# A change to a kernel

A Trainium2 kernel in raw Bass. Each change is traced through the code before it is run; then its result is given, and at the end why.

## The inputs

The reference program's inputs, by name, type and shape:

~~~text
x: float32 [4, 256, 48, 48]
L0_conv_w1: float32 [128, 256, 7, 7]
L0_conv_b1: float32 [128]
L0_conv_w2: float32 [49, 128, 1, 1]
L0_conv_b2: float32 [49]
L0_conv_bn_gamma: float32 [49]
L0_conv_bn_beta: float32 [49]
L0_conv_bn_mean: float32 [49]
L0_conv_bn_var: float32 [49]
L0_ffn_Wr: float32 [256, 8]
L0_ffn_br: float32 [8]
L0_ffn_W1: float32 [8, 256, 512]
L0_ffn_b1: float32 [8, 512]
L0_ffn_W2: float32 [8, 512, 256]
L0_ffn_b2: float32 [8, 256]
L0_ffn_gamma: float32 [256]
L0_ffn_beta: float32 [256]
~~~

## The kernel

This version passes the check below. Parts that the changes do not touch are left out, as marked.

~~~python
from contextlib import ExitStack
import concourse.bass as bass
from concourse import mybir
from concourse.bass import ds
ALU = mybir.AluOpType
ACT = mybir.ActivationFunctionType
F32 = mybir.dt.float32
F32R = mybir.dt.float32r
F16 = mybir.dt.float16
BF16 = mybir.dt.bfloat16
U32 = mybir.dt.uint32
AX = mybir.AxisListType
P = 128
B, C, HH, WW = 4, 256, 48, 48
KS = 7
ROWS = [3, 0, 1, 2, 4, 5, 6]
TAPS = KS * KS
SIDE = HH // 2
IMGS = B * 4
PIX = SIDE * SIDE
N = IMGS * PIX
SB = N // B
CC = C // P
CMID = 128
TR = 4
TT = TR * SIDE
NT = SIDE // TR
# ... lines 28 to 36 stand in the diff
V_TURNS = CC * NT // 2
OG = 16
W_HOMES = 6
UC, VC = 2 * OG * NP, 2 * VCOLS
W_IN_V = 4
DATA_BITS, TAP_BITS = 11, 14
ATT_SCALE = 1024.0
EPAD = 66
# ... lines 45 to 52 stand in the diff
CENTRE = TAPS // 2
BN_STEPS = 6
THIRDS = (0, 64, 96)
SIG_STEPS = 7
EXPERTS = 8
UNITS_1, UNITS = EXPERTS + 1, 2 * EXPERTS + 1
STAGES, UNITS_SLOT = 3, {0: 1, 1: 2, 2: 2, 3: 2, 4: 2, 5: 2, 6: 2, 7: 2, 8: 2}
NORM_AT, MAPS_AT = 5, 8
SUMS_AT = 448
class Steps:
    def __init__(self, eng, sem, run, per, first=0):
        self.eng, self.sem, self.base, self.n = eng, sem, run * per, first
    def did(self, ins):
        self.n += 1
        ins.then_inc(self.sem, 1)
    def settle(self):
        after(self.eng, self.sem, self.base + self.n)
    def at(self, n):
        assert self.n == n, (self.n, n)
# ... lines 72 to 86 left out
def toom_tables():
    import numpy as np
    data, taps, back = np.zeros((NP, NP)), np.zeros((NP, KS)), np.zeros(NP)
    for k in range(NP):
        roots = [p for j, p in enumerate(POINTS) if j != k]
        poly = np.poly(roots)[::-1]
        data[k, :len(poly)] = poly
        if k < NP - 1:
            norm = np.prod([POINTS[k] - p for p in roots])
            taps[k] = [POINTS[k] ** j for j in range(KS)]
# ... lines 97 to 103 left out
        back[k] = 1.0 / (norm * by_data * by_taps)
    return data, taps, back
def data_table():
# ... lines 107 to 109 left out
    for tile in range(TILES):
        for q in range(NP):
            w = MO * tile + q - KS // 2
# ... lines 113 to 126 left out
TB = BROWS * SIDE
NB = -(-SIDE // BROWS)
# ... lines 129 to 151 left out
MAP = NB * TB
# ... lines 153 to 162 left out
def mix_phase(nc, xt, w1g, b1, w2, b2, bn_gamma, bn_beta, bn_mean, bn_var, ident_d, spread_d, data_d, tap_d, xs_d, attn_d, ln_d, t_d, stat_d,
# ... lines 164 to 169 left out
    MAGS_THEN = (1, 3)
    V_LATE = U_PAIR - V_TURNS
    V_SLOTS = V_TURNS * BI // 2
    LN_PARTS, NORM_PARTS = {1: 0, 2: 1, 3: 2}, {0: 0, 2: 1, 4: 2}
    XHI_AT, SPREAD_AT, BN_AT, LN_BACK_AT = 5, 4, 4, 5
    XBUFS = 3
    POOL_SET = 3
    BACK = [float(v) for v in toom_tables()[2]]
    with ExitStack() as ctx:
        def sb(name, shape, dt):
            return ctx.enter_context(nc.sbuf_tensor(name, shape, dt))
        def ps(name, shape):
            return ctx.enter_context(nc.psum_tensor(name, shape, F32))
        def sem(name):
            return ctx.enter_context(nc.semaphore(name))
        U = sb("U", [P, NP, 2, PIECES, CMID], F16)
# ... lines 186 to 192 stand in the diff
        stage = [xs_all[:, k * 4 * C * 2:(k + 1) * 4 * C * 2].bitcast(F32) for k in range(STAGES)]
        spare = sb("spare", [1, 1], F32)
        Td = sb("Td", [TT, 2, VCOLS], F16)
        st = sb("st", [TT, 2, NT, 6], F32)
        mv = sb("mv", [TT, 2, NT, 2], F32)
        ve = sb("ve", [TT, 2, NT], F32)
        nmean = sb("nmean1", [TT, IMGS, NT], F32)
        sized = sb("sized", [TT, IMGS, NT], F32)
        sizes_all = sb("sizes", [P, IMGS, NT], F32)
        sizes = sizes_all[0:TT]
        bsplit = sizes_all[:, :, :].rearrange("p n t -> p (n t)")[:, 0:TAPS]
        order = sb("order", [TT, TT], F32)
        shift = sb("shift1", [TT, 2, NT], F32)
        rstd = sb("rstd", [TT, 2, NT], F32)
        mhalf = sb("mhalf", [TT, NT], F32)
        mx = sb("mx", [TT, BI, NT], F32)
        sm = sb("sm", [TT, BI, NT], F32)
        w2s = E[0:TAPS, 0, 0:CMID]
        w2T = sb("w2T", [CMID, TAPS], F32)
        bnp = sb("bnp", [TAPS, 8], F32)
        bias_rows = sb("bias_rows", [P, NT, TAPS], BF16)
        bias_ones = sb("bias_ones", [P, TT], BF16)
        ones = sb("ones", [P, P], F32)
        b1s = sb("b1s", [CMID, 1], F32)
        mags = sb("mags", [OG * KS, OGS], F32)
# ... lines 218 to 227 stand in the diff
        at += 2 * TB
        ln_short = work[0:IMGS, at:at + 2 * TL].rearrange("p (w x) -> p w x", w=2)
        at += 2 * TL
        lnT = work[0:TB, at:at + 2 * NB * IMGS].rearrange("p (w x) -> p w x", w=2)
        Uf = U[:, :, :, :, :].rearrange("p k a z n -> p (k a z n)")
        Vf = [V[:, s].rearrange("p b k c i n -> p (b k c i n)") for s in range(2)]
        xf = xall[:, :, :, :].rearrange("p s t c -> p (s t c)").bitcast(F16)
        UP = 2 * PIECES * CMID
        def spread_part(flat, at, d, imgs):
            nb, cols = (NB, TB) if d == 0 else (NB - 1, R * SIDE if d < 0 else TB)
            end = at + imgs * nb * cols
            return flat[0:TB, at:end].rearrange("p (n t o) -> p n t o", n=imgs, t=nb), end
        G_COLS = (GW * (len(EDGE) + 1) + 7) // 8 * 8
        G = Uf[:, 0:GW * (len(EDGE) + 1)].rearrange("p (v x) -> p v x", x=GW)
        A, ends = [{}, {}], {2: G_COLS}
        for g, (_, imgs, _) in enumerate(GROUPS):
# ... lines 244 to 249 left out
        aT = [xf[:, 0:EARLY * MAP].rearrange("p (i x) -> p i x", i=EARLY),
              Uf[:, ends[2]:ends[2] + BI * MAP].rearrange("p (i x) -> p i x", i=BI)]
        at = ends[2] + BI * MAP
# ... lines 253 to 264 left out
        at = 2 * NB * IMGS
# ... lines 266 to 270 left out
        pM = ps("pM", [P, 3, 512])
# ... lines 272 to 304 left out
        m_ready = sem("m_ready")
        m_copied = sem("m_copied")
        y_step = sem("y_step")
# ... lines 308 to 363 left out
        def items_of(slots, key, first):
            if key not in slots:
                return range(0)
            at = first + sum(v for k, v in slots.items() if k < key)
# ... lines 368 to 383 left out
        w_homes = ([V[:, 1].rearrange("p b k c i n -> p (b k c i n)").bitcast(F32)[
                       0:OG * KS, g * KS * C:(g + 1) * KS * C] for g in range(W_IN_V)]
                   + [work[0:OG * KS, g * KS * C:(g + 1) * KS * C] for g in range(W_HOMES - W_IN_V)])
        wst = [w_homes[g % W_HOMES] for g in range(OGS)]
        at = (W_HOMES - W_IN_V) * KS * C
        Gs = work[0:OG * KS, at:at + UC].rearrange("p (a n) -> p a n", a=2)
        Gt = work[0:OG * KS, at + UC:at + UC + NP * OG]
        dg = work[0:OG * KS, at + UC + NP * OG:at + UC + NP * OG + 2 * OG * KS].rearrange("p (a n) -> p a n", a=2)
        spots = U[:, :, :, :, CMID - 2 * OG:CMID].bitcast(F32).rearrange("p k a z n -> p (k a z) n")
        def u_out(a, u):
            pair, piece = u // U_PAIR, 2 * (u % U_PAIR)
            return U[:, :, a, piece:piece + 2, 2 * pair * OG:2 * (pair + 1) * OG].rearrange("p k z n -> p z k n")
        def u_in(u):
            banks = pA if u % 2 else pM[:, 0:2]
            return banks[:, :, 0:UC].rearrange("p z (k n) -> p z k n", n=2 * OG)
        def v_place(m):
            n, j = m // V_TURNS, m % V_TURNS
            return n, j // (V_TURNS // CC), j % (V_TURNS // CC)
        def v_out(hl, m):
            n, c, g = v_place(m)
# ... lines 404 to 411 stand in the diff
            return (b + 1) * SM_ALL if b < B - 2 else sm_base(b) + SM_EACH * (i + 1)
        def sm_base(b):
            return min(b, B - 2) * SM_ALL + max(b - B + 2, 0) * BI * SM_EACH
        def l_bank(b, i):
            return pV[:, 0, :] if b == B - 1 and i % 2 == 0 else pL
        def a_bank(b, i, h):
            if b < B - 1:
                return pA[:, h, :]
            return (pL, pV[:, 0, :])[h] if i == 2 else (pA[:, 0, :], pV[:, 1, :])[h]
        def map_of(n, hl):
            if n < FILED:
                return aTs[:, n % 2, hl, :]
            g = 0 if n < EARLY else 1
            return aT[g][hl * LO:hl * LO + TAPS, n - GROUPS[g][0], :]
        def map_parts(b, i):
            if b < B - 1:
                return 1, [(slice(0, PIX), pA[0:TAPS, :, 0:PIX // 2])]
            return 2, [(slice(h * PIX // 2, (h + 1) * PIX // 2), a_bank(b, i, h)[0:TAPS, 0:PIX // 2]) for h in range(2)]
# ... lines 430 to 449 left out
        def _(sp):
# ... lines 451 to 460 left out
            def store_attn(n):
                sp.wait_ge(alo_ready, 2 * (n + 1))
                sp.dma_start(attn_d[:, :, n * MAP:(n + 1) * MAP], aTs[:, n % 2]).then_inc(at_stored[n % 2], 16)
# ... lines 464 to 493 left out
            def load_back(n):
                if n >= XB:
                    sp.wait_ge(o_ready, T_SUMS * (n - XB + 1))
                else:
                    sp.wait_ge(m_ready, NP * (B - 1) + X_FREE[n])
# ... lines 499 to 518 left out
            for hl in range(2):
                sp.dma_start(aT[0][hl * LO:hl * LO + TAPS, 0:FILED, :],
# ... lines 521 to 526 left out
            sp.wait_ge(m_ready, NP * (B - 1) + G_FREE)
# ... lines 528 to 552 left out
        def _(pool):
            nc.gpsimd.memset(mhalf[:, :], -0.5).then_inc(set_up, 1)
            nc.gpsimd.memset(ones[:, :], 1.0).then_inc(set_up, 1)
            nc.gpsimd.memset(E[:, :, NT * TAPS:], 0.0).then_inc(set_up, 1)
            pool.wait_ge(set_up, POOL_SET)
            def rsqrt(n):
# ... lines 559 to 568 left out
                nc.gpsimd.tensor_tensor(sized[:, n], sized[:, n], ones[0:TT, 0:NT], ALU.add).then_inc(size_step, 1)
# ... lines 570 to 574 left out
            nc.gpsimd.tensor_tensor(bnp[:, 6:7], bnp[:, 5:6], mhalf[0:TAPS, 0:1], ALU.pow).then_inc(bn_rstd, 1)
            for n in range(3, IMGS):
                rsqrt(n)
                if n == BI:
                    pool.wait_ge(u_turned, U_TURNS)
                    pool.wait_ge(size_step, 2 * (n + 1))
                    nc.gpsimd.memset(aTs[:, :, :, PIX:MAP], 0.0).then_inc(map_pads, 1)
            def scale(n):
# ... lines 583 to 594 left out
            pool.wait_ge(m_ready, NP * (B - 1) + A_FREE)
# ... lines 596 to 600 left out
            pool.wait_ge(m_ready, NP * (B - 1) + NP - 2)
            nc.gpsimd.memset(mhalf2, -0.5).then_inc(set_up2, 1)
            pool.wait_ge(m_ready, NP * B)
# ... lines 604 to 606 left out
            for n in range(IMGS):
                scale(n)
        @block.scalar
        def _(act):
            def normalise_x(n, strips=range(NT)):
                act.wait_ge(rstd_step, 2 * (n + 1))
                for t in strips:
                    last = nc.scalar.activation(xa[:, n % XBUFS, t, :], xa[:, n % XBUFS, t, :], ACT.Identity,
                                                bias=shift[:, n % 2, t:t + 1], scale=rstd[:, n % 2, t:t + 1])
                if NT - 1 in strips:
                    last.then_inc(xn_ready, 1)
            def magnitude(g):
                act.wait_ge(w_loaded[g], 16)
                if g > 0:
                    act.wait_ge(mag_ready, g)
                nc.scalar.activation(spots[0:OG * KS, 0:KS * C // OG, :], wst[g].rearrange("p (r n) -> p r n", n=OG), ACT.Abs,
                                     accum_out=mags[:, g:g + 1]).then_inc(mag_ready, 1)
            def v_high(m):
                b = m // (BI * V_TURNS)
                act.wait_ge(v_turned, m + 1)
                if b >= 2:
                    act.wait_ge(m_ready, NP * (b - 1))
                nc.scalar.copy(v_out(0, m), v_in(m)).then_inc(vhi_ready, 1)
            def u_high(u):
# ... lines 631 to 643 stand in the diff
                nc.scalar.activation(k, k, ACT.Relu, bias=b1s[:, 0:1], scale=back_w[:, 0:1]).then_inc(k1_ready, 1)
            def exp(b, i):
                act.wait_ge(sm_step, shifted(b, i))
                nc.scalar.activation(E[:, i, 0:NT * TAPS], E[:, i, 0:NT * TAPS], ACT.Exp).then_inc(exp_ready, 1)
            def a_high(b, i):
                n = BI * b + i
                if n == 0:
                    act.wait_ge(map_pads, 1)
                if n < FILED and n >= 2:
                    act.wait_ge(at_stored[n % 2], 16 * (n // 2))
                if n >= FILED:
                    act.wait_ge(maps_cleared, 1 if n < EARLY else 2)
                parts, found = map_parts(b, i)
                for h, (part, bank) in enumerate(found):
                    act.wait_ge(aT_ready, 2 * n + (h + 1) * 2 // parts)
                    nc.scalar.copy(map_to(n, 0, part, parts), bank).then_inc(ahi_ready, 2 // parts)
# ... lines 660 to 665 left out
            def evict(n):
                if n == 0:
                    act.wait_ge(ln_ready, 2)
                    act.wait_ge(m_ready, NP * B)
# ... lines 670 to 676 left out
                for t in range(NB):
# ... lines 678 to 680 left out
                    nc.scalar.activation(ts_[n % TSB][0:rows, t, :], pM[0:rows, (T_SUMS * n + t // 2) % OBANKS, t % 2 * C:(t % 2 + 1) * C],
                                         ACT.Identity, bias=lnT[0:rows, 1, at:at + 1], scale=lnT[0:rows, 0, at:at + 1]).then_inc(t_made, 1)
            def spread_high(items):
                for u in items:
                    act.wait_ge(spread, u + 1)
                    if u == 0:
                        act.wait_ge(m_ready, NP * (B - 1))
                        act.wait_ge(a_zeroed, 2)
                    if u == NE:
                        act.wait_ge(m_ready, NP * B)
# ... lines 691 to 695 left out
            for pair in range(PAIRS_OG):
                for j in range(U_PAIR):
# ... lines 698 to 702 left out
                    if j in MAGS_THEN and pair + 1 < PAIRS_OG:
                        magnitude(2 * (pair + 1) + MAGS_THEN.index(j))
                    if j in NORM_PARTS:
                        normalise_x(pair + 1, third(NORM_PARTS[j]))
                    if j == XHI_AT:
                        x_high(pair + 1)
            for b in range(B):
                for k in range(NP):
                    m = V_TURNS * BI * (b + 1) + 2 * k
                    turns = b < B - 1 and k < V_SLOTS
                    if turns:
                        v_high(m)
                    if b == 0 and k == 1:
                        act.wait_ge(w2_turned, 2)
                        nc.scalar.copy(w2T[:, :], pL[:, 0:TAPS]).then_inc(w2_ready, 1)
                    if k in SPLIT_SLOT and BI * (b + 1) + SPLIT_SLOT[k] < IMGS:
                        x_high(BI * (b + 1) + SPLIT_SLOT[k])
                    if 0 < b < B - 1 and MAPS_AT < k <= MAPS_AT + BI:
                        a_high(b - 1, k - MAPS_AT - 1)
# ... lines 722 to 729 stand in the diff
                        v_high(m + 1)
                    if b > 0 and 1 <= k <= BI:
                        exp(b - 1, k - 1)
                    if b == B - 1:
                        if 2 <= k < 2 + BI:
                            a_high(b - 1, k - 2)
                        spread_high(early_items(k, 0))
                        if k < NP - 1:
                            spread_high(early_items(k, 1))
            spread_high(early_items(NP - 1, 1))
            for i in range(BI):
                relu(B - 1, i)
            for n in range(IMGS):
                evict(n)
                spread_high(late_items(n))
                if n in TURN_AT:
# ... lines 746 to 749 left out
        def _(dve):
            tt, stt = nc.vector.tensor_tensor, nc.vector.scalar_tensor_tensor
            Et = E[:, :, 0:NT * TAPS].rearrange("p i (t k) -> p i t k", k=TAPS)
            def ln_stats(n, strips):
                s = Steps(dve, ln_step, n, LN_STEPS, strips[0])
# ... lines 755 to 757 left out
            def ln(n, strips=range(NT)):
                i = n % 2
                ln_stats(n, strips)
                s = Steps(dve, ln_step, n, LN_STEPS, NT)
# ... lines 762 to 767 left out
                s.did(nc.vector.tensor_scalar(ve[:, i, :], mv[:, i, :, 1], 1e-6, None, ALU.add))
# ... lines 769 to 783 left out
            def tap_scale(pair):
                s = Steps(dve, sig_step, pair, SIG_STEPS)
                t, mine = sg[:, pair], slice(2 * pair * OG, 2 * (pair + 1) * OG)
                dve.wait_ge(bound_ready, pair + 1)
                s.did(nc.vector.tensor_reduce(t[:, 0:1], pM[:, 2, 0:2 * OG * KS], AX.X, ALU.max))
                s.settle()
                s.did(nc.vector.tensor_scalar(t[:, 0:1], t[:, 0:1], 2.0 ** -100, 2.0 ** 100, ALU.max, ALU.min))
                s.settle()
                s.did(nc.vector.tensor_scalar(t[:, 1:2].bitcast(U32), t[:, 0:1].bitcast(U32), 0x7F800000, None,
                                              ALU.bitwise_and))
                s.settle()
                s.did(nc.vector.tensor_scalar(t[:, 2:3], t[:, 1:2], 2.0 ** -TAP_BITS, None, ALU.mult))
                s.settle()
                s.did(nc.vector.reciprocal(t[:, 3:4], t[:, 2:3]))
                s.settle()
                if pair == 0:
                    dve.wait_ge(tap_loaded, 16)
                if pair >= 2:
                    dve.wait_ge(u_turned, U_PAIR * (pair - 1))
                s.did(nc.vector.tensor_scalar(Gs[:, pair % 2, :], Gt, t[0:OG * KS, 3:4], None, ALU.mult))
                s.did(nc.vector.tensor_copy(back_w[mine, :], t[mine, 2:3]))
                s.at(SIG_STEPS)
# ... lines 806 to 836 stand in the diff
                L = l_bank(b, i)[0:TT, 0:NT * TAPS].rearrange("p (t k) -> p t k", t=NT)
                dve.wait_ge(logits_ready, BI * b + i + 1)
                s.did(nc.vector.tensor_reduce(mx[:, i, :], L, AX.X, ALU.max))
                s.settle()
                s.did(nc.vector.tensor_scalar(mx[:, i, :], mx[:, i, :], 0.0, None, ALU.max))
                s.settle()
                after(dve, aT_ready, 2 * (BI * (b - 1) + i + 1))
                s.did(stt(Et[:, i], L, 0.0, mx[:, i, :, None].broadcast_to([TT, NT, TAPS]),
                          ALU.max, ALU.subtract))
                s.at(shifted(b, i))
            def normalise(b, i, imgs=1):
                n, these = BI * b + i, slice(i, i + imgs)
                s = Steps(dve, sm_step, 0, 0, normed(b, i) - NORM_EACH)
                largest_, total, e, size = mx[:, these, :], sm[:, these, :], Et[:, these], sizes[:, n:n + imgs, :]
                dve.wait_ge(sizes_ready, min(b + 1, B - 1))
                dve.wait_ge(exp_ready, n + imgs)
                s.did(nc.vector.reciprocal(largest_, size))
                s.did(nc.vector.tensor_reduce(total, e, AX.X, ALU.add))
                s.settle()
                s.did(stt(total, total, 1.0 / ATT_SCALE, size, ALU.mult, ALU.mult))
                s.settle()
                s.did(nc.vector.reciprocal(total, total))
                s.settle()
                s.did(tt(e, e, total[:, :, :, None].broadcast_to([TT, imgs, NT, TAPS]), ALU.mult))
                s.settle()
                centre = e[:, :, :, CENTRE]
                s.did(stt(centre, largest_, -ATT_SCALE, centre, ALU.mult, ALU.add))
                s.settle()
                s.did(nc.vector.tensor_scalar(centre, centre, ATT_SCALE, None, ALU.add))
# ... lines 866 to 876 left out
            def statistics(n):
                s = Steps(dve, t_step, n, T_STEPS)
# ... lines 879 to 888 left out
                s.did(nc.vector.tensor_scalar(ve2[:, :], mv2[:, :, 1], 1e-5, None, ALU.add))
# ... lines 890 to 893 left out
            def accumulate(n):
                b, i = n // BI, n % BI
                s = Steps(dve, acc_step, added(n), NB)
                s.settle()
                dve.wait_ge(rstd_step2, 2 * n + 1)
                if n == ADDED * BI:
                    dve.wait_ge(m_ready, NP * B)
                for t in range(NB):
# ... lines 902 to 907 left out
                    else:
                        s.did(stt(to, t_, r, to, ALU.mult, ALU.add))
# ... lines 910 to 924 left out
            def take_ln_back():
                dve.wait_ge(ln_back, 1)
                back = pV[:, 1, 0:2 * NB * IMGS].rearrange("p (w x) -> p w x", w=2)
                whole = (NB - 1) * IMGS
                nc.vector.tensor_copy(lnT[0:TL], back[0:TL]).then_inc(ln_ready, 1)
                nc.vector.tensor_copy(lnT[TL:TB, :, 0:whole], back[TL:TB, :, 0:whole]).then_inc(ln_ready, 1)
# ... lines 931 to 935 left out
            def spread_low(items):
                for u in items:
                    dve.wait_ge(ahi_spread, u + 1)
                    nc.vector.tensor_tensor(spread_to(1, u), spread_from(u), spread_to(0, u),
                                            ALU.subtract).then_inc(alo_spread, 1)
            def split_bias():
                s = Steps(dve, bias_split, 0, 1)
                dve.wait_ge(w2_turned, 2)
                dve.wait_ge(w2_ready, 1)
                found = pL[:, P:P + TAPS]
                s.did(nc.vector.memset(bias_ones[0:64], 1.0 / 64))
                s.did(nc.vector.memset(bias_ones[64:P], 1.0 / 32))
                for k, first in enumerate(THIRDS):
                    rows = slice(first, P)
                    part = (found if k == 0 else bsplit)[rows]
                    s.did(nc.vector.tensor_copy(bias_rows[rows], part[:, None, :].broadcast_to([P - first, NT, TAPS])))
# ... lines 952 to 956 left out
            def bn_scales():
                s = Steps(dve, bn_step, 0, BN_STEPS, 2)
# ... lines 959 to 962 left out
                s.did(stt(bnp[:, 0:1], bnp[:, 0:1], bnp[:, 7:8], bnp[:, 2:3], ALU.mult, ALU.add))
                s.settle()
                s.did(nc.vector.tensor_scalar(w2T[0:TAPS, :], ident[0:TAPS, 0:TAPS], bnp[:, 0:1], None, ALU.mult))
# ... lines 966 to 970 left out
            for pair in range(PAIRS_OG):
                for j in range(U_PAIR):
# ... lines 973 to 986 left out
                    if pair == 0 and j == 2:
                        dve.wait_ge(par_loaded, 16 * 7)
                        s = Steps(dve, bn_step, 0, BN_STEPS)
                        s.did(nc.vector.tensor_scalar(bnp[:, 5:6], bnp[:, 4:5], 1e-5, None, ALU.add))
# ... lines 991 to 994 left out
            for b in range(B):
                for k in range(NP):
# ... lines 997 to 1002 left out
                    if 0 < b < B - 1 and MAPS_AT < k <= MAPS_AT + BI:
                        a_low(b - 1, k - MAPS_AT - 1)
                    if k == 0 and b > 0:
                        y_end(b - 1, 1)
                    if b == 0 and k == 2:
                        split_bias()
                    if b == 0 and k == 1:
                        nc.vector.tensor_copy(order[:, :].rearrange("p (r o t) -> p r o t", r=TR, o=MO),
                                              ident[0:TT, 0:TT].rearrange("p (r t o) -> p r o t", r=TR, o=MO)).then_inc(order_made, 1)
                    if b > 0 and k == 0:
                        take_sizes(b)
                    if b == B - 1 and k == 0:
                        take_ln()
                    if b == B - 1 and k == LN_BACK_AT:
                        take_ln_back()
# ... lines 1018 to 1025 stand in the diff
                        shift_logits(b - 1, k - 1)
                    if 0 < b < B - 1 and k == NORM_AT:
                        normalise(b - 1, 0, BI)
                    if LN_SLOT.get(k) is not None and BI * (b + 1) + LN_SLOT[k] < IMGS:
                        ln(BI * (b + 1) + LN_SLOT[k])
                    if turns:
                        v_low(m + 1)
                    if b == B - 1:
                        if 1 <= k <= BI:
# ... lines 1035 to 1042 stand in the diff
                        for u in range(first, first + UNITS_SLOT.get(k, 0)) if b == B - 1 else ():
                            take_unit(u)
            y_end(B - 1, 1)
            spread_low(early_items(NP - 1, 1))
            nc.vector.memset(mv2[96:TB, NB - 1, :], 0.0).then_inc(pads_set, 1)
            dve.wait_ge(pads_set, 1)
            for n in range(IMGS):
                if 1 <= n <= BI:
                    normalise(B - 1, n - 1)
                statistics(n)
                spread_low(late_items(n))
                if n in TURN_AT:
                    a_low(B - 1, TURN_AT[n])
                if n < BI:
                    shift_logits(B - 1, n)
                if n in STATS_AT:
# ... lines 1059 to 1067 left out
            nc.vector.tensor_reduce(means[:, :, 0:ADDED], summed[:, :, 0:ADDED], AX.X, ALU.add).then_inc(mean_step, 1)
            nc.vector.tensor_copy(means[:, :, ADDED:B - 1], summed[:, :, ADDED:B - 1, 0]).then_inc(mean_step, 1)
            nc.vector.tensor_reduce(means[:, :, B - 1], summed[:, :, B - 1, 0:BI:BY_PE % BI], AX.X, ALU.add).then_inc(mean_step, 1)
            nc.vector.tensor_reduce(shifts, pC[:, SHIFTS:SHIFTS + NB * IMGS].rearrange("p (b x) -> p b x", b=B),
                                    AX.X, ALU.add).then_inc(mean_step, 1)
# ... lines 1073 to 1075 left out
            nc.vector.tensor_tensor(means, means, shifts[:, None, :].broadcast_to([P, CC, B]),
                                    ALU.add).then_inc(mean_step, 1)
# ... lines 1078 to 1082 left out
        def _(pe):
# ... lines 1084 to 1097 left out
                if u % U_PAIR == 0:
                    pe.wait_ge(sig_step, SIG_STEPS * (pair + 1))
                if u >= 2:
                    pe.wait_ge(u_ready, u - 1)
                for z in range(2):
                    piece = 2 * (u % U_PAIR) + z
                    c, row = piece // KS, ROWS[piece % KS]
                    for a in range(2):
                        last = nc.tensor.matmul(u_in(u)[:, z, :, a * OG:(a + 1) * OG],
                                                wst[2 * pair + a][:, row * C + c * P:row * C + (c + 1) * P],
                                                Gs[:, pair % 2, :], start=True, stop=True)
                last.then_inc(u_turned, 1)
            def bound(pair):
                pe.wait_ge(mags_spread, 2 * (pair + 1))
                nc.tensor.matmul(pM[:, 2, 0:2 * OG * KS], ones[0:OG * KS, :], dg[:, :, :].rearrange("p a n -> p (a n)"),
                                 start=True, stop=True).then_inc(bound_ready, 1)
# ... lines 1114 to 1138 stand in the diff
                                       piece == PIECES - 1 and hi_u == 1)
                if c == CC - 1:
                    last.then_inc(m_ready, 1)
            def logits(b, i):
                pe.wait_ge(k1_ready, BI * b + i + 1)
                if i == 0 and b < B - 1:
                    pe.wait_ge(sizes_ready, b + 1)
                if i == 0 and b > 0:
                    pe.wait_ge(sm_step, shifted(b - 1, BI - 1))
                elif i > 0 and b < B - 1:
                    pe.wait_ge(sm_step, shifted(b, i - 1))
                elif i > 1:
                    pe.wait_ge(sm_step, shifted(b, i - 2))
                L = l_bank(b, i)[0:TT, 0:NT * TAPS]
                nc.tensor.matmul(L, bias_ones[:, :], bias_rows[:, :, :].rearrange("p t k -> p (t k)"),
                                 start=True, stop=False)
                for t in range(NT):
                    at = i * PIX + t * TT
                    last = nc.tensor.matmul(L[:, t * TAPS:(t + 1) * TAPS], ydata[:, at:at + TT], w2T[:, :],
                                            start=False, stop=(t == NT - 1))
                last.then_inc(logits_ready, 1)
            def turn_a(b, i):
# ... lines 1161 to 1164 left out
                elif b == B - 1 and i == 3:
                    pe.wait_ge(alo_ready, 2 * (n - 1))
                elif n > 0:
                    pe.wait_ge(alo_ready, 2 * n)
                for h in range(2):
                    for t in range(NT // 2):
                        at = (h * NT // 2 + t) * TAPS
# ... lines 1172 to 1176 left out
            for pair in range(PAIRS_OG):
# ... lines 1178 to 1185 left out
                if pair == 0:
                    pe.wait_ge(bn_step, BN_STEPS)
                    nc.tensor.transpose(pL[:, 0:TAPS], w2s, ident[0:TAPS, 0:TAPS]).then_inc(w2_turned, 1)
                    nc.tensor.matmul(pL[0:P, P:P + TAPS], ones[0:TAPS, 0:P], w2T[0:TAPS, :],
                                     start=True, stop=True).then_inc(w2_turned, 1)
            pe.wait_ge(u_ready, U_TURNS)
            def spread_taps(u):
# ... lines 1193 to 1196 left out
                for w in range(k * slot, (k + 1) * slot):
                    at = window(d, h, w) + G0
                    v = 1 + EDGE.index(w) if w in EDGE else 0
                    o = (w % slot) * imgs * nb
                    first = block_0 * TB + h * SIDE + w % MO * TILES + w // MO
                    last = nc.tensor.matmul(spread_banks[u % SBANKS][:, o:o + imgs * nb], G[0:LO + TAPS, v, at:at + P],
                                            aT[g][0:LO + TAPS, :, first:first + (nb - 1) * TB + 1:TB], start=True, stop=True)
                last.then_inc(spread, 1)
            def attend(n):
                pe.wait_ge(x_back[n % XB], 32 * (n // XB + 1))
                g = 0 if n < EARLY else 1
                for u in range(T_SUMS):
# ... lines 1209 to 1211 left out
                    for t in range(2 * u, min(2 * u + 2, NB)):
                        terms = [(d, a, x) for d in (0, -1, 1) if 0 <= t + d < NB
                                 for a, x in ((0, 0), (0, 1), (1, 0))]
                        for k, (d, a, x) in enumerate(terms):
                            ki, ko = rows_of(t + d), rows_of(t) if d >= 0 else R * SIDE
                            last = nc.tensor.matmul(
                                pM[0:ko, (T_SUMS * n + u) % OBANKS, (t % 2) * C:(t % 2 + 1) * C],
# ... lines 1219 to 1300 left out
            pe.wait_ge(y_step, B * Y_STEPS)
# ... lines 1302 to 1329 left out
TOPK, FH = 2, 512
# ... lines 1331 to 1349 left out
def ffn_phase(nc, mean, wsum, consts, t_d, stat_d, ew1, eb1, ew2, eb2, gamma, beta, out):
    ident, wrs, brs = consts
    with ExitStack() as ctx:
        def sb(name, shape, dt):
            return ctx.enter_context(nc.sbuf_tensor(name, shape, dt))
# ... lines 1355 to 1370 left out
        w1h = sb("w1h", [P, TOPK, CC, FH], F16)
        w1l = sb("w1l", [P, TOPK, CC, FH], F16)
        w2h = sb("w2h", [P, TOPK, FB, C], F16)
        w2l = sb("w2l", [P, TOPK, FB, C], F16)
# ... lines 1375 to 1379 left out
        xs2 = sb("xs2", [P, 2, 2, CC, CT, P], F16)
        xT = sb("xT", [P, XSLOTS, 2, CC, CN], F16)
        gf = sb("gf", [P, GBUFS, CN], F32)
        gh = sb("gh", [P, 2, JB, CN], F16)
        gl = sb("gl", [P, 2, JB, CN], F16)
# ... lines 1385 to 1512 left out
        def _(pool):
# ... lines 1514 to 1516 left out
            def add_beta(b, m):
# ... lines 1518 to 1521 left out
                nc.gpsimd.tensor_tensor(tb[:, s], tk[:, m % TBUFS], bet[:, None, :].broadcast_to([P, CT, C]),
                                        ALU.add).then_inc(bias_added, 1)
# ... lines 1524 to 1541 left out
        def _(act):
            def split_w1(b):
                if not is_first(b):
                    act.wait_ge(h_ready, JB * CHUNKS * b)
                for k in range(TOPK):
# ... lines 1547 to 1549 left out
                    nc.scalar.activation(w1h[:, k], w1r[:, k], ACT.Copy, scale=scale_of(W1_UP)).then_inc(w1hi_ready, 1)
            def split_w2(b):
# ... lines 1552 to 1554 left out
                for k in range(TOPK):
                    nc.scalar.activation(w2h[:, k], w2r[:, k], ACT.Copy,
                                         scale=wvs[:, ds(TOPK * b + k, 1)]).then_inc(w2hi_ready, 1)
            def take_x(b, m):
# ... lines 1559 to 1562 left out
                for c in range(CC):
                    last = nc.scalar.activation(xs2[:, s, 0, c], tnk[:, m % NBUFS, :, c * P:(c + 1) * P], ACT.Copy, scale=X_SCALE)
                last.then_inc(xh_ready, 1)
            def gelus(b, m):
                n, s = CHUNKS * b + m, m % 2
                def high(j):
                    act.wait_ge(gelu_done, JB * n + j + 1)
                    nc.scalar.activation(gh[:, s, j, :], gf[:, (JB * m + j) % GBUFS, :], ACT.Copy,
                                         scale=scale_of(G_UP)).then_inc(gh_ready, 1)
                if not (is_first(b) and m < 2):
                    act.wait_ge(y_ready, CT * (n - 1))
                for j in range(JB):
# ... lines 1575 to 1577 left out
                    nc.scalar.activation(gf[:, (JB * m + j) % GBUFS, :], pH[:, (JB * m + j) % HBUFS, 0:CN], ACT.Gelu,
                                         bias=b1c[:, j // FB, j % FB:j % FB + 1], scale=scale_of(W1_DOWN)).then_inc(gelu_done, 1)
# ... lines 1580 to 1582 left out
            def normalise(b, m):
# ... lines 1584 to 1588 left out
                for t in range(CT):
                    last = nc.scalar.activation(tnk[:, m % NBUFS, t, :], tk[:, m % TBUFS, t, :], ACT.Identity,
                                                bias=xs[:, m % TBUFS, 1, t:t + 1], scale=xs[:, m % TBUFS, 0, t:t + 1])
# ... lines 1592 to 1622 left out
        def _(dve):
            tt, stt = nc.vector.tensor_tensor, nc.vector.scalar_tensor_tensor
            s = Steps(dve, r_step, 0, R_STEPS)
# ... lines 1626 to 1631 left out
            def softmax_divide(src, dst, col):
                do(nc.vector.tensor_reduce(rc[:, col:col + 1], src, AX.X, ALU.add))
                do(nc.vector.reciprocal(rc[:, col:col + 1], rc[:, col:col + 1]))
                do(nc.vector.tensor_scalar(dst, src, rc[:, col:col + 1], None, ALU.mult))
            def scales():
                s = Steps(dve, sc_step, 0, SC_STEPS)
# ... lines 1638 to 1640 left out
                s.did(stt(scale_of(HB), scale_of(V1), 2.0 * C, wsum[:, EXPERTS:EXPERTS + 1], ALU.mult, ALU.add))
# ... lines 1642 to 1655 left out
            def take_x(b, m):
                n, sl = CHUNKS * b + m, m % 2
                dve.wait_ge(xh_ready, n + 1)
                for c in range(CC):
                    last = stt(xs2[:, sl, 1, c], tnk[:, m % NBUFS, :, c * P:(c + 1) * P], X_SCALE, xs2[:, sl, 0, c],
# ... lines 1661 to 1680 left out
            do(nc.vector.tensor_scalar(rc[:, 6:7], rc[:, 5:6], 1.0, None, ALU.add))
# ... lines 1682 to 1692 left out
            def split_w1(b):
                s = Steps(dve, bias_step, b, 3)
                for k in range(TOPK):
                    dve.wait_ge(w1hi_ready, TOPK * b + k + 1)
                    stt(w1l[:, k], w1r[:, k], scale_of(W1_UP), w1h[:, k], ALU.mult, ALU.subtract).then_inc(w1_step, 1)
# ... lines 1698 to 1701 left out
            def sum_b2(b):
                s = Steps(dve, bias_step, b, 3, 1)
# ... lines 1704 to 1707 left out
                s.did(stt(b2c[:, 1, :], b2r[:, 1, :], wbc[:, ds(TOPK * b + 1, 1)], b2c[:, 0, :],
                          ALU.mult, ALU.add))
            def add_b2(b, m):
# ... lines 1711 to 1713 left out
                tt(tnk[:, m % NBUFS], tnk[:, m % NBUFS], b2c[:, 1, None, :].broadcast_to([P, CT, C]),
                   ALU.add).then_inc(b2_added, 1)
            def split_w2(b, high=False):
                for k in range(TOPK):
# ... lines 1718 to 1722 left out
                    stt(w2l[:, k], w2r[:, k], wvs[:, ds(TOPK * b + k, 1)], w2h[:, k],
                        ALU.mult, ALU.subtract).then_inc(w2_step, 1)
            def split_hidden(b, m, blocks):
                n, sl = CHUNKS * b + m, m % 2
                for j in blocks:
                    dve.wait_ge(gh_ready, JB * n + j + 1)
                    stt(gl[:, sl, j, :], gf[:, (JB * m + j) % GBUFS, :], scale_of(G_UP), gh[:, sl, j, :],
                        ALU.mult, ALU.subtract).then_inc(g_step, 1)
            def sum_up(b, m):
                n, sl = CHUNKS * b + m, m % 2
                s = Steps(dve, z_step, n, Z_ALL)
                s.settle()
                dve.wait_ge(b2_added, n + 1)
                def add(t):
                    dve.wait_ge(y_ready, CT * n + t + 1)
                    s.did(stt(z[:, t, :], pY[:, t, 0:C], scale_of(Y_DOWN), tnk[:, m % NBUFS, t, :], ALU.mult, ALU.add))
                def stats(t):
                    s.did(nc.vector.bn_stats(st[:, t, :], z[:, t, :]))
                add(0)
                for t in range(1, CT):
                    add(t)
# ... lines 1744 to 1751 left out
                s.did(nc.vector.tensor_scalar(ve[:, :], mv[:, :, 1], 1e-5, None, ALU.add))
                s.at(Z_VE)
            def finish(b, m):
# ... lines 1755 to 1757 left out
                s = Steps(dve, z_step, n, Z_ALL, Z_VE)
                for t in range(CT):
                    s.did(stt(z[:, t, :], z[:, t, :], mv[:, t, 0:1], gam[:, :], ALU.subtract, ALU.mult))
# ... lines 1761 to 1765 left out
                for t in range(CT):
                    s.did(stt(o[:, sl, t, :], z[:, t, :], rstd[:, t:t + 1], tb[:, sl, t, :],
                              ALU.mult, ALU.add))
                s.at(Z_ALL)
            def finish_last():
# ... lines 1771 to 1776 left out
                for t in range(CT):
                    s = Steps(dve, end_step, t, E_ALL)
                    dve.wait_ge(y_ready, CT * n + t + 1)
                    s.did(stt(z[:, t, :], pY[:, t, 0:C], scale_of(Y_DOWN), tnk[:, m % NBUFS, t, :], ALU.mult, ALU.add))
# ... lines 1781 to 1785 left out
                    s.did(nc.vector.tensor_scalar(ve[:, t:t + 1], mv[:, t, 1:2], 1e-5, None, ALU.add))
                    s.at(E_VE)
                    s.did(stt(z[:, t, :], z[:, t, :], mv[:, t, 0:1], gam[:, :], ALU.subtract, ALU.mult))
                    s.settle()
                    dve.wait_ge(end_rstd, t + 1)
                    s.did(stt(o[:, sl, t, :], z[:, t, :], rstd[:, t:t + 1], tb[:, sl, t, :], ALU.mult, ALU.add))
# ... lines 1792 to 1800 left out
            def body(b):
                for m in range(CHUNKS):
# ... lines 1803 to 1808 left out
                    elif not is_first(b):
# ... lines 1810 to 1877 left out
def program(nc, xt, w1g, b1, w2, b2, bn_gamma, bn_beta, bn_mean, bn_var, wr, br, ew1, eb1, ew2, eb2,
            gamma, beta, ident_d, spread_d, data_d, tap_d, out):
    xs_d = nc.dram_tensor("xs_scratch", (N, 2, C), F16, kind="Internal").ap()
    attn_d = nc.dram_tensor("attn_scratch", (TAPS, 2, FILED * MAP), F16, kind="Internal").ap()
# ... lines 1882 to 1885 left out
        def sb(name, shape):
            return ctx.enter_context(nc.sbuf_tensor(name, shape, F32))
# ... lines 1888 to 1894 left out
def kernel(**inputs):
# ... lines 1896 to 1902 left out
    arrays = {
# ... lines 1904 to 1906 left out
        "w2": a["L0_conv_w2"].reshape(TAPS, CMID),
        "b2": a["L0_conv_b2"].reshape(TAPS, 1),
        "bn_gamma": a["L0_conv_bn_gamma"].reshape(TAPS, 1),
        "bn_beta": a["L0_conv_bn_beta"].reshape(TAPS, 1),
        "bn_mean": a["L0_conv_bn_mean"].reshape(TAPS, 1),
        "bn_var": a["L0_conv_bn_var"].reshape(TAPS, 1),
# ... lines 1913 to 1934 left out
~~~

## The check

Each version is built for the chip and then run in the instruction-level simulator with its race detector on. The run must end, and the outputs must be finite and agree with the reference within bounds. A version can fail by a data race, a semaphore race, a deadlock, NaN or inf, wrong values, a read of memory that it has not written, or a refusal by the build. The simulator fills memory that was never written with NaN and refuses most reads of bytes that still belong to an earlier tile.

## Change 1, to the kernel above

~~~diff
--- before.py
+++ after.py
@@ -28,9 +28,13 @@
 BI = IMGS // B
 MO = 8
 TILES = SIDE // MO
-POINTS = [p for a in (1.0, 0.53125, 1.65625, 0.28125, 3.15625, 1.15625) for p in (a, -a)] + [0.0]
+POINTS = [p for a, b in ((1.0, 0.53125), (1.65625, 0.28125), (3.15625, 1.15625)) for p in (a, b, -a, -b)] + [0.0]
 NP = len(POINTS) + 1
 PAIRS = (NP - 2) // 2
+PLUS = [4 * (p // 2) + p % 2 for p in range(PAIRS)]
+MINUS = [k + 2 for k in PLUS]
+USES = PAIRS + 2
+COPIES = PAIRS + 1
 ROWT = SIDE * TILES
 BW = BI * ROWT
 VCOLS = NP * TR * TILES
@@ -45,8 +49,8 @@
 LN_STEPS = 2 * NT + 2
 LN_SLOT = {0: 1, 3: 2, 6: 3, 10: 4}
 SPLIT_SLOT = {2: 1, 5: 2, 8: 3, 13: 4}
-Y_EACH = 2 + MO
-Y_STEPS = 2 + Y_EACH * (PAIRS - 1) + 2
+Y_EACH = 1 + MO
+Y_STEPS = 1 + Y_EACH * (PAIRS - 1) + 2
 SHIFTS_EACH, NORM_EACH = 3, 7
 SM_EACH = SHIFTS_EACH + NORM_EACH
 SM_ALL = BI * SHIFTS_EACH + NORM_EACH
@@ -186,7 +190,7 @@
         V = sb("V", [P, 2, 2, NP, CC, BI, ROWT], F16)
         xall = sb("xa", [P, XBUFS, NT, C], F32)
         xa = xall[0:TT]
-        work = sb("work", [P, (6 + MO) * BW + 2 * MAP], F32)
+        work = sb("work", [P, (5 + MO) * BW + 2 * MAP], F32)
         E = sb("E", [TT, BI, NT * TAPS + EPAD - TAPS], F32)
         xs_all = sb("xs1", [P, 2 * NT * 2 * C], F16)
         xs = xs_all[0:TT, :].rearrange("p (s t a c) -> p s t a c", s=2, t=NT, a=2)
@@ -218,10 +222,11 @@
         sg = sb("sg", [P, PAIRS_OG, 4], F32)
         back_w = sb("back_w", [CMID, 1], F32)
         ydata = work[:, 0:MO * BW]
-        sd = work[:, MO * BW:(MO + 4) * BW].rearrange("p (a s n) -> p a s n", a=2, s=2)
-        msb = work[:, (MO + 4) * BW:(MO + 6) * BW].rearrange("p (a n) -> p a n", a=2)
-        aTs = work[0:TAPS, (MO + 6) * BW:].bitcast(F16).rearrange("p (i a n) -> p i a n", i=2, a=2)
-        at = (MO + 6) * BW
+        first_sum = work[:, MO * BW:(MO + 1) * BW]
+        diff = work[:, (MO + 1) * BW:(MO + 3) * BW].rearrange("p (a n) -> p a n", a=2)
+        msb = work[:, (MO + 3) * BW:(MO + 5) * BW].rearrange("p (a n) -> p a n", a=2)
+        aTs = work[0:TAPS, (MO + 5) * BW:].bitcast(F16).rearrange("p (i a n) -> p i a n", i=2, a=2)
+        at = (MO + 5) * BW
         ln_rows = work[0:IMGS * NT, at:at + 2 * TT].rearrange("p (w x) -> p w x", w=2)
         at += 2 * TT
         ln_whole = work[0:(NB - 1) * IMGS, at:at + 2 * TB].rearrange("p (w x) -> p w x", w=2)
@@ -404,8 +409,16 @@
             return V[:, (n // BI) % 2, hl, :, c, n % BI, g * 2 * TR * TILES:(g + 1) * 2 * TR * TILES]
         def v_in(m):
             return pV[:, m % 2, 0:VC].rearrange("p (k x) -> p k x", k=NP)
-        def y_pair(b, p):
-            return b * Y_STEPS + (2 if p == 0 else Y_EACH * (p - 1) + 4)
+        def use_of(k):
+            return 2 * (k // 4) + k % 2 if k < 2 * PAIRS else PAIRS + k - 2 * PAIRS
+        def m_bank(b, k):
+            return pM[:, (USES * b + use_of(k)) % 3, 0:BW]
+        def y_diff(b, p):
+            return b * Y_STEPS + (1 if p == 0 else Y_EACH * (p - 1) + 2)
+        def y_evens(b, p):
+            return y_diff(b, p) + MO // 2
+        def copied(b, p):
+            return COPIES * b + p + (1 if p < 2 else 2)
         def shifted(b, i):
             return b * SM_ALL + SHIFTS_EACH * (i + 1) if b < B - 2 else sm_base(b) + SM_EACH * i + SHIFTS_EACH
         def normed(b, i):
@@ -631,13 +644,18 @@
                 act.wait_ge(u_turned, u + 1)
                 nc.scalar.copy(u_out(0, u), u_in(u)).then_inc(uhi_ready, 1)
             def copy_m(b, p):
-                act.wait_ge(m_ready, NP * b + 2 * p + 1)
+                act.wait_ge(m_ready, NP * b + PLUS[p] + 1)
                 if p >= 2:
-                    act.wait_ge(y_step, y_pair(b, p - 2))
+                    act.wait_ge(y_step, y_diff(b, p - 2))
                 elif b > 0:
-                    act.wait_ge(y_step, y_pair(b - 1, PAIRS - 2 + p))
-                nc.scalar.activation(msb[:, p % 2, :], pM[:, (NP * b + 2 * p) % 3, 0:BW], ACT.Copy,
-                                     scale=BACK[2 * p]).then_inc(m_copied, 1)
+                    act.wait_ge(y_step, y_diff(b - 1, PAIRS - 2 + p))
+                nc.scalar.activation(msb[:, p % 2, :], m_bank(b, PLUS[p]), ACT.Copy,
+                                     scale=2.0 * BACK[PLUS[p]]).then_inc(m_copied, 1)
+            def copy_sum(b):
+                act.wait_ge(m_ready, NP * b + MINUS[0] + 1)
+                if b > 0:
+                    act.wait_ge(y_step, y_evens(b - 1, 1))
+                nc.scalar.activation(first_sum, m_bank(b, MINUS[0]), ACT.Copy, scale=BACK[PLUS[0]]).then_inc(m_copied, 1)
             def relu(b, i):
                 act.wait_ge(y_step, (b + 1) * Y_STEPS)
                 k = ydata[:, i * PIX:(i + 1) * PIX]
@@ -722,8 +740,10 @@
                     if b > 0 and k == 0:
                         for i in range(BI):
                             relu(b - 1, i)
-                    if k % 2 == 1 and k // 2 < PAIRS:
-                        copy_m(b, k // 2)
+                    if k - 1 in PLUS:
+                        copy_m(b, PLUS.index(k - 1))
+                    if k - 1 == MINUS[0]:
+                        copy_sum(b)
                     if LN_SLOT.get(k - 1) is not None and BI * (b + 1) + LN_SLOT[k - 1] < IMGS:
                         normalise_x(BI * (b + 1) + LN_SLOT[k - 1])
                     if turns:
@@ -806,31 +826,32 @@
             y = [ydata.rearrange("p (r o t) -> p o r t", o=MO, t=TILES)[:, o] for o in range(MO)]
             def tiles_of(a):
                 return a.rearrange("p (r t) -> p r t", t=TILES)
-            def y_points(b, p, between=()):
-                s = Steps(dve, y_step, b, Y_STEPS, 0 if p == 0 else Y_EACH * (p - 1) + 2)
-                dve.wait_ge(m_copied, PAIRS * b + p + 1)
-                dve.wait_ge(m_ready, NP * b + 2 * p + 2)
-                m, a = pM[:, (NP * b + 2 * p + 1) % 3, 0:BW], POINTS[2 * p]
-                s.did(stt(sd[:, p % 2, 0, :], m, BACK[2 * p + 1], msb[:, p % 2, :], ALU.mult, ALU.add))
-                s.did(stt(sd[:, p % 2, 1, :], m, -BACK[2 * p + 1], msb[:, p % 2, :], ALU.mult, ALU.add))
-                spread_low(between)
+            def y_points(b, p):
+                s = Steps(dve, y_step, 0, 0, y_diff(b, p) - 1)
+                a, back, total = POINTS[PLUS[p]], BACK[PLUS[p]], m_bank(b, MINUS[p])
+                dve.wait_ge(m_copied, copied(b, p))
+                dve.wait_ge(m_ready, NP * b + MINUS[p] + 1)
+                s.settle()
+                s.did(stt(diff[:, p % 2, :], total, -back, msb[:, p % 2, :], ALU.mult, ALU.add))
                 if p == 0:
                     return
-                s.settle()
                 if p == 1:
+                    dve.wait_ge(m_copied, COPIES * b + 3)
                     after(dve, logits_ready, BI * b)
-                    for o in range(MO):
-                        s.did(stt(y[o], tiles_of(sd[:, 1, o % 2, :]), a ** o, tiles_of(sd[:, 0, o % 2, :]),
-                                  ALU.mult, ALU.add))
-                else:
-                    for o in range(MO):
-                        s.did(stt(y[o], tiles_of(sd[:, p % 2, o % 2, :]), a ** o, y[o], ALU.mult, ALU.add))
+                for o in range(0, MO, 2):
+                    s.did(stt(y[o], tiles_of(total), back * a ** o, tiles_of(first_sum) if p == 1 else y[o],
+                              ALU.mult, ALU.add))
+                s.at(y_evens(b, p))
+                dve.wait_ge(y_step, y_diff(b, p))
+                for o in range(1, MO, 2):
+                    s.did(stt(y[o], tiles_of(diff[:, p % 2, :]), a ** o, tiles_of(diff[:, 0, :]) if p == 1 else y[o],
+                              ALU.mult, ALU.add))
             def y_end(b, which):
                 s = Steps(dve, y_step, b, Y_STEPS, Y_STEPS - 2 + which)
                 s.settle()
                 k, o = ((NP - 2, 0), (NP - 1, MO - 1))[which]
                 dve.wait_ge(m_ready, NP * b + k + 1)
-                m = tiles_of(pM[:, (NP * b + k) % 3, 0:BW])
+                m = tiles_of(m_bank(b, k))
                 s.did(stt(y[o], m, BACK[k], y[o], ALU.mult, ALU.add))
             def shift_logits(b, i):
                 s = Steps(dve, sm_step, 0, 0, shifted(b, i) - SHIFTS_EACH)
@@ -1018,8 +1039,9 @@
                     first = early_items(k, 0) if b == B - 1 else ()
                     if b == B - 1 and 1 <= k <= BI:
                         shift_logits(b - 1, k - 1)
-                    if k % 2 == 0 and k > 0:
-                        y_points(b, k // 2 - 1, first)
+                    spread_low(first)
+                    if k - 1 in MINUS:
+                        y_points(b, MINUS.index(k - 1))
                     if k == NP - 1:
                         y_end(b, 0)
                     if 0 < b < B - 1 and 1 <= k <= BI:
@@ -1035,8 +1057,6 @@
                             normalise(b - 1, k - 1)
                         if 2 <= k < 2 + BI:
                             a_low(b - 1, k - 2)
-                        if k % 2:
-                            spread_low(first)
                         if k < NP - 1:
                             spread_low(early_items(k, 1))
                         first = sum(UNITS_SLOT[s] for s in UNITS_SLOT if s < k)
@@ -1114,25 +1134,26 @@
             def product(b, k, piece, hi_u, hi_v, start, stop):
                 c, d = piece // KS, ROWS[piece % KS] - KS // 2
                 first, end = TILES * max(0, -d), TILES * min(SIDE, SIDE - d)
-                out = pM[:, (NP * b + k) % 3, 0:BW].rearrange("p (i n) -> p i n", i=BI)
+                out = m_bank(b, k).rearrange("p (i n) -> p i n", i=BI)
                 return nc.tensor.matmul(out[:, :, first:end], U[:, k, hi_u, piece, :],
                                         V[:, b % 2, hi_v, k, c, :, first + TILES * d:end + TILES * d],
-                                        start=start, stop=stop)
+                                        start=start and k not in MINUS, stop=stop, skip_group_check=k in MINUS)
             def conv(b, k, c):
-                g = NP * b + k
                 if c == 0:
                     if k == 0:
                         pe.wait_ge(vlo_ready, V_TURNS * BI * (b + 1))
-                    if g >= 3:
-                        pb, pk = (g - 3) // NP, (g - 3) % NP
-                        if pk == NP - 1:
-                            pe.wait_ge(y_step, (pb + 1) * Y_STEPS)
-                        elif pk == NP - 2:
-                            pe.wait_ge(y_step, (pb + 1) * Y_STEPS - 1)
-                        elif pk % 2:
-                            pe.wait_ge(y_step, y_pair(pb, pk // 2))
+                    use = USES * b + use_of(k) - 3
+                    if k in MINUS:
+                        pe.wait_ge(m_copied, copied(b, MINUS.index(k)))
+                    elif use >= 0:
+                        pb, p = use // USES, use % USES
+                        if p >= PAIRS:
+                            pe.wait_ge(y_step, pb * Y_STEPS + Y_STEPS - 1 + p - PAIRS)
+                        elif p == 0:
+                            pe.wait_ge(y_step, y_diff(pb, 0))
+                            pe.wait_ge(m_copied, COPIES * pb + 3)
                         else:
-                            pe.wait_ge(m_copied, PAIRS * pb + pk // 2 + 1)
+                            pe.wait_ge(y_step, y_evens(pb, p))
                 for piece in range(c * KS, (c + 1) * KS):
                     for hi_u, hi_v in ((0, 0), (0, 1), (1, 0)):
                         last = product(b, k, piece, hi_u, hi_v, piece == 0 and hi_u + hi_v == 0,
~~~

### Trace

1. Hunks in order.
- POINTS now runs a, b, -a, -b. New PLUS, MINUS, USES, COPIES.
- Y_EACH goes from 10 to 9; Y_STEPS has 1 step for pair 0.
- `work` loses one BW. `sd` is replaced by `first_sum` and `diff`; `msb` and `aTs` move down.
- New helpers `use_of`, `m_bank`, `y_diff`, `y_evens`, `copied` map pM banks and counts of y_step and m_copied.
- ACT: `copy_m` reads the plus product; new `copy_sum`; new slots.
- DVE: `y_points` is rewritten, `y_end` uses `m_bank`, `spread_low(first)` moves.
- PE: `product` accumulates a minus product onto its plus product; `conv` has new waits.

2. Numbers. With NP=14 and PAIRS=6, PLUS is 0,1,4,5,8,9 and MINUS is 2,3,6,7,10,11. `use_of` for k=0..13 gives 0,1,0,1,2,3,2,3,4,5,4,5,6,7. USES is 8, so the bank is (8b+use)%3. For b=0, k=0 and 2 share bank 0, k=1 and 3 bank 1, k=4 and 6 bank 2, k=5 and 7 bank 0.

3. Is the algebra the same? The points are symmetric about zero with 12 other roots each, so the norm at -a equals the norm at a. The code that sets `by_data` and `by_taps` is left out, but the roots differ only in sign. With total = M+ plus M-, `diff` = 2·back·M+ − back·total = back·(M+ − M-). Evens add back·aᵒ·total and odds aᵒ·diff. For p=1 the addends are `first_sum` = back·total0 (a is 1.0) and `diff[:, 0, :]`. These match the old `sd` sums.

4. Does the minus product add rather than overwrite? The plus group's first matmul is piece 0, ROWS[0]=3, d=0, so it covers all columns with start=True and sets their bits. The minus uses `start=start and k not in MINUS`, hence False throughout. The Trainium skill's PSUM page says a matmul without the first flag adds where the bit is set. ACT's read between them does not alter bits. Nothing else starts in that bank between, since the interleaved product is in another bank.

5. Counts of m_copied. ACT slots: k=1 copies p0 (count 1), k=2 p1 (2), k=3 `copy_sum` (3), k=5 p2 (4), k=6 p3 (5), k=9 p4 (6), k=10 p5 (7). `copied(b, p)` gives 1,2,4,5,6,7, plus 7b. The counts agree.

6. Counts of y_step. `y_diff` for p=0,1,2 is 1,2,11; p=1 makes 1+4+4=9 steps, ending at 10, so p=2 begins with n=10. After p=5: 1+45=46, and two `y_end` steps make 48 = Y_STEPS. `s.at(y_evens(b, p))` sees y_diff+4. The assertions hold.

7. Bank reuse by PE. k=4, b>0: use 8b-1 is the previous use 7, waiting for Y_STEPS·(pb+1), the last `y_end`. k=0: previous use 5, `y_evens(pb, 5)`. k=1: use 6, Y_STEPS-1. k=5: use 0, `y_diff` and m_copied 3, so both readers of bank 0 are waited for. k=8: `y_evens(b, 1)`; k=13: `y_evens(b, 4)`. Minus products wait for `copied`. No write meets a reader.

8. SBUF hazards. `msb` slot p%2 is rewritten after `y_diff(b, p - 2)`, its only reader. `first_sum` is rewritten after `y_evens(b-1, 1)`. `diff` is protected by `s.settle()` at the head of `y_points`; odds wait for `y_diff(b, p)`. `y` for p=1 waits for `after(dve, logits_ready, BI * b)`. Each name is written before it is read.

9. Space. BW is 4·72=288; `work` keeps 13·288+2·MAP, at least 4896 columns. The setup use reaches 3584+448+224+224=4480. It fits.

10. Does a wait cycle appear? conv(b,2) needs ACT slot 1, conv(b,3) slot 2, conv(b,6) slot 5, conv(b,11) slot 10: always the slot before. DVE needs are older (conv(b,5) needs DVE slot 3, conv(b,13) slot 11). Slot 9 of ACT has `a_high` before the copy that conv(b,10) needs; the PE place of `turn_a` is left out. `spread_low(first)` in odd slots now precedes `a_low`; at b=3, k=5 it would matter if `early_items(5, 0)` were non-empty, and that table is left out. No cycle is shown.

11. Two readers of one PSUM bank. Is there a place where ACT and DVE read the same bank with no order? For p=0, DVE runs in slot 3:
`dve.wait_ge(m_copied, copied(b, p))` (count 7b+1), `dve.wait_ge(m_ready, NP * b + MINUS[p] + 1)` (14b+3), then `stt(diff[:, p % 2, :], total, ...)` reading bank (8b)%3.
ACT also runs in slot 3: `act.wait_ge(m_ready, NP * b + MINUS[0] + 1)`, the same 14b+3, then `nc.scalar.activation(first_sum, m_bank(b, MINUS[0]), ...)`, the same bank, all partitions and columns.

12. Does an earlier or later line order them? DVE asks only for m_copied 7b+1, which is `copy_m` p0; `copy_sum` is 7b+3. ACT's y_step wait is `y_evens(b - 1, 1)`, of the previous round, and absent for b=0. DVE's wait for 7b+3 stands under p==1, after the p=0 read. ACT's wait for `y_diff(b, 0)` is in `copy_m` p=2, after `copy_sum`. Work shared in slot 3, `v_high` and then `v_low`, puts ACT's earlier copy before DVE and does not reach `copy_sum`. So both start on the same m_ready value.

13. Is read against read a fault? The PSUM page of the Trainium skill says two engines on one bank and quadrant at once raise a collision, ScalarE read with VectorE read included, with wrong data for the readers. The other shared PSUM reads that can be followed are ordered: `split_bias` reads `pL` only after w2_ready, counted by ACT's copy from the same `pL`. In the old code ACT read the plus bank and DVE the minus bank, which were different. The new overlap is introduced here, in every b.

14. Weighing. Algebra, counts, write hazards and space hold. The unordered ACT and DVE reads of bank (8b)%3 are certain from the printed waits, first at b=0 after k=2. The remaining doubt is whether the detector reports read against read; the check names PSUM bank conflicts. The forecast is a data race by bank conflict.

Verdict before the run: it fails with a data race (chance of passing: 33 in 100).

### Result

The version failed with a data race.

~~~text
PsumBankConflict: PSUM bank conflict (core 0): DVE READ(pM) and the earlier Activation READ(pM) both use PSUM bank 0, partitions 0-31, and nothing orders them: the earlier instruction is Activation instruction #113 and engine DVE is only synchronized with Activation instructions through #112.
Prior Instruction I-765 : ACT Activation wait:S[m_ready]>=3 out=[dt.float32@work_set+2304:[[4944, 128], [1, 288]]] in=[dt.float32@pM_set:[[1536, 128], [1, 288]], 0, -0.28743702163795787, 0] func=ActivationFunctionType.Copy  update:S[m_copied]++1
Current Instruction I-1855 : DVE TensorScalarPtr wait:S[m_ready]>=3 out=[dt.float32@work_set+2592:[[4944, 128], [1, 288]]] in=[dt.float32@pM_set:[[1536, 128], [1, 288]], 0.28743702163795787, dt.float32@work_set+3168:[[4944, 128], [1, 288]]] op0=AluOpType.mult reverse0=False op1=AluOpType.add reverse1=False apply_transpose=False is_tensor_scalar_addr=False is_scalar_tensor_tensor=True is_tensor_tensor_scan=False negate_second_output=False  update:S[y_step]++1
Prior Instruction Traceback:
  File
~~~

## Trying a fix

Steps 11 and 12 found this. The prior instruction is `copy_sum` at b=0, the current one the p=0 `diff` read of bank 0; both wait for m_ready 3. DVE must wait for `COPIES * b + 3` before that read. The message is cut at its traceback.

~~~diff
--- before.py
+++ after.py
@@ -830,5 +830,5 @@
                 s = Steps(dve, y_step, 0, 0, y_diff(b, p) - 1)
                 a, back, total = POINTS[PLUS[p]], BACK[PLUS[p]], m_bank(b, MINUS[p])
-                dve.wait_ge(m_copied, copied(b, p))
+                dve.wait_ge(m_copied, max(copied(b, p), COPIES * b + 3))
                 dve.wait_ge(m_ready, NP * b + MINUS[p] + 1)
                 s.settle()
@@ -837,5 +837,4 @@
                     return
                 if p == 1:
-                    dve.wait_ge(m_copied, COPIES * b + 3)
                     after(dve, logits_ready, BI * b)
                 for o in range(0, MO, 2):
~~~

The maximum gives m_copied 7b+3 for p=0 and p=1, so `copy_sum` ends before DVE touches its bank; pairs 2 to 5 keep 4 to 7. The wait under p==1 is subsumed. No count or space changes. `copy_sum` waits on this round's m_ready and the previous round's y_step, so no cycle is visible. The main risk is a hidden fault, likely the moved `spread_low(first)` at b=3, whose item table is left out. Chance of passing: 84 in 100.

The patched version passed the check.

The pass confirms that DVE's p=0 read now follows `copy_sum` and that no hidden fault shows in the simulator; it was not run on a chip. The patch cures the fault and gives up only the overlap of those two reads. "DVE must wait" is too strong: ACT waiting for `y_diff(b, 0)` would also order the pair. PE's `COPIES * pb + 3` wait is now redundant but harmless. The forecast's doubt about `spread_low(first)` rested on left-out lines.

## Why change 1 failed

The deciding rule is the one on the Trainium skill's PSUM page: two engines may not access one bank and quadrant at once, reads included. Before the change ACT read the plus product's bank and DVE the minus product's, so their reads needed no order. The fault can also show on a chip: that page measured ScalarE read against VectorE read raising `PSUM_COLLISION`, with wrong data for readers. This kernel was not run on a chip.

The trace in hindsight. Steps 11 and 12 decided it. The run settles step 14's doubt that the detector reports read against read.

One clause of step 14 is false: it says that the check names PSUM bank conflicts, but the check as printed lists a data race and does not mention bank conflicts. The forecast does not depend on that clause. Recounted: Y_STEPS 1+9·5+2 = 48, `y_diff` 1, 2, 11, and 3584+448+224+224 = 4480 all hold; the message's row of 4944 exceeds the stated minimum of 4896.

Step 3 rested on the left-out `by_data` and `by_taps`, and step 10 on the left-out `turn_a` and `early_items` lines. The patched version keeps those parts unchanged, so its pass supports them in the simulator. "In every b" follows from the code; the failing run shows only b=0.

To carry over. When a change makes ScalarE and VectorE both read one quadrant of one PSUM bank, check that something orders the two reads: a wait, direct or through another engine, on a count made once the other's read has ended. Two waits on the same matmul count do not order them, and two reads can collide just as a read and a write can.
